# Prefetching the residual input rows in the graph-expert stage through a four-tile ring kept in the idle staging buffer

A Trainium2 kernel in raw Bass, reviewed for correctness before it was run.

## The reference

~~~python
import numpy as np
import jax
import jax.numpy as jnp
def _softmax(x, axis=-1):
    return jax.nn.softmax(x, axis=axis)
def _gelu(x):
    return jax.nn.gelu(x, approximate=True)
def _silu(x):
    return jax.nn.silu(x)
def _sigmoid(x):
    return jax.nn.sigmoid(x)
def _layernorm(x, axis=-1, eps=1e-05):
    m = jnp.mean(x, axis=axis, keepdims=True)
    v = jnp.var(x, axis=axis, keepdims=True)
    return (x - m) / jnp.sqrt(v + eps)
def _scatter_add(tgt, idx, src, axis=0):
    return tgt.at[idx].add(src)
def _segment_sum(src, seg, n):
    return jax.ops.segment_sum(src, seg, n)
kernel_name = 'mk_gps_d1_gnn_r8_096f5d'
def setup_inputs(seed: int=0):
    np.random.seed(seed)
    _w = jnp.asarray
    def _rec_inputs():
        import jax
        import jax.numpy as jnp
        _gk = jax.random.key(seed)
        x = -0.0003929 + 0.9999 * jax.random.normal(jax.random.fold_in(_gk, 1), (1250, 512), jnp.float32)
        src = jax.random.randint(jax.random.fold_in(_gk, 2), (40000,), 0, 1250, jnp.int32)
        dst = jnp.minimum((1250 * jax.random.uniform(jax.random.fold_in(_gk, 3), (40000,)) ** 2.0).astype(jnp.int32), 9999)
        _o = jnp.argsort(dst, stable=True)
        src = src[_o]
        dst = dst[_o]
        return (x, src, dst)
    x, src, dst = _rec_inputs()
    def _L0_gnn_setup():
        import jax, jax.numpy as jnp
        import numpy as np
        N_NODES = 4096
        N_EDGES = 32768
        D = 512
        NUM_EXPERTS = 4
        TOP_K = 2
        LAYERS = 2
        key = jax.random.key(seed)
        ks = jax.random.split(key, 8)
        x = jax.random.normal(ks[0], (N_NODES, D), dtype=jnp.float32)
        edge_index = jax.random.randint(ks[1], (2, N_EDGES), 0, N_NODES, dtype=jnp.int64)
        s = 1.0 / np.sqrt(D)
        gate_W = jax.random.uniform(ks[2], (D, NUM_EXPERTS), jnp.float32, -s, s)
        gate_b = jax.random.uniform(ks[3], (NUM_EXPERTS,), jnp.float32, -s, s)
        Wl = jax.random.uniform(ks[4], (NUM_EXPERTS, LAYERS, D, D), jnp.float32, -s, s)
        bl = jax.random.uniform(ks[5], (NUM_EXPERTS, LAYERS, D), jnp.float32, -s, s)
        Wr = jax.random.uniform(ks[6], (NUM_EXPERTS, LAYERS, D, D), jnp.float32, -s, s)
        return {'x': x, 'gate_W': gate_W, 'gate_b': gate_b, 'Wl': Wl, 'bl': bl, 'Wr': Wr, 'edge_index': edge_index}
    _L0_gnn_all = _L0_gnn_setup()
    _L0_gnn_in = {k: v for k, v in _L0_gnn_all.items() if k in ('gate_W', 'gate_b', 'Wl', 'bl', 'Wr')}
    del _L0_gnn_all
    def _L0_mix_setup():
        import jax, jax.numpy as jnp
        import numpy as np
        DEPTH, DIM, HEADS, DIM_HEAD, NBF, MULT = (2, 512, 8, 64, 256, 4)
        INNER = HEADS * DIM_HEAD
        def layernorm(x, g, b, eps=1e-05):
            mu = jnp.mean(x, axis=-1, keepdims=True)
            var = jnp.mean((x - mu) ** 2, axis=-1, keepdims=True)
            return (x - mu) * jax.lax.rsqrt(var + eps) * g + b
        def softmax_kernel(data, proj, is_query, eps=0.0001):
            d = data.shape[-1]
            normalizer = d ** (-0.25)
            ratio = proj.shape[0] ** (-0.5)
            data_dash = jnp.einsum('bhnd,md->bhnm', data * normalizer, proj)
            diag = jnp.sum(data ** 2, axis=-1, keepdims=True) * 0.5 * normalizer ** 2
            if is_query:
                m = jnp.max(data_dash, axis=-1, keepdims=True)
            else:
                m = jnp.max(data_dash, axis=(-2, -1), keepdims=True)
            m = jax.lax.stop_gradient(m)
            return ratio * (jnp.exp(data_dash - diag - m) + eps)
        key = jax.random.key(seed)
        ks = jax.random.split(key, 16)
        s = 0.02
        B, N = (4, 1024)
        inp = {'x': jax.random.normal(ks[0], (B, N, DIM), jnp.float32), 'ln1_g': jnp.ones((DEPTH, DIM), jnp.float32), 'ln1_b': jnp.zeros((DEPTH, DIM), jnp.float32), 'ln2_g': jnp.ones((DEPTH, DIM), jnp.float32), 'ln2_b': jnp.zeros((DEPTH, DIM), jnp.float32), 'Wq': jax.random.normal(ks[1], (DEPTH, DIM, INNER), jnp.float32) * s, 'bq': jnp.zeros((DEPTH, INNER), jnp.float32), 'Wk': jax.random.normal(ks[2], (DEPTH, DIM, INNER), jnp.float32) * s, 'bk': jnp.zeros((DEPTH, INNER), jnp.float32), 'Wv': jax.random.normal(ks[3], (DEPTH, DIM, INNER), jnp.float32) * s, 'bv': jnp.zeros((DEPTH, INNER), jnp.float32), 'Wo': jax.random.normal(ks[4], (DEPTH, INNER, DIM), jnp.float32) * s, 'bo': jnp.zeros((DEPTH, DIM), jnp.float32), 'proj': jax.random.normal(ks[5], (DEPTH, NBF, DIM_HEAD), jnp.float32), 'W1': jax.random.normal(ks[6], (DEPTH, DIM, DIM * MULT), jnp.float32) * s, 'b1': jnp.zeros((DEPTH, DIM * MULT), jnp.float32), 'W2': jax.random.normal(ks[7], (DEPTH, DIM * MULT, DIM), jnp.float32) * s, 'b2': jnp.zeros((DEPTH, DIM), jnp.float32)}
        return inp
    _L0_mix_all = _L0_mix_setup()
    _L0_mix_in = {k: v for k, v in _L0_mix_all.items() if k in ('ln1_g', 'ln1_b', 'ln2_g', 'ln2_b', 'Wq', 'bq', 'Wk', 'bk', 'Wv', 'bv', 'Wo', 'bo', 'proj', 'W1', 'b1', 'W2', 'b2')}
    del _L0_mix_all
    def _L0_ffn_setup():
        import jax, jax.numpy as jnp
        import numpy as np
        MARK_AX = 0
        OPCODE_BASE = 16
        OP_SHL = OPCODE_BASE + 23
        OP_SHR = OPCODE_BASE + 24
        ALU_LO = 64
        ALU_HI = 80
        AX_CARRY_LO = 96
        OUTPUT_LO = 128
        OUTPUT_HI = 144
        B, SEQ, D = (8, 4096, 512)
        key = jax.random.key(seed)
        ks = jax.random.split(key, 6)
        x = jax.random.uniform(ks[0], (B, SEQ, D), dtype=jnp.float32) * 0.4
        mark = (jax.random.uniform(ks[1], (B, SEQ)) < 0.75).astype(jnp.float32)
        op_sel = jax.random.randint(ks[2], (B, SEQ), 0, 3)
        lo = jax.random.randint(ks[3], (B, SEQ), 0, 16)
        hi = jax.random.randint(ks[4], (B, SEQ), 0, 16)
        sa = jax.random.randint(ks[5], (B, SEQ), 0, 16)
        oh = lambda idx: jax.nn.one_hot(idx, 16, dtype=jnp.float32)
        x = x.at[..., MARK_AX].set(mark)
        x = x.at[..., OP_SHL].set((op_sel == 1).astype(jnp.float32))
        x = x.at[..., OP_SHR].set((op_sel == 2).astype(jnp.float32))
        x = x.at[..., ALU_LO:ALU_LO + 16].set(oh(lo))
        x = x.at[..., ALU_HI:ALU_HI + 16].set(oh(hi))
        x = x.at[..., AX_CARRY_LO:AX_CARRY_LO + 16].set(oh(sa))
        return {'x_bd': x}
    _L0_ffn_all = _L0_ffn_setup()
    _L0_ffn_in = {k: v for k, v in _L0_ffn_all.items() if k in ()}
    del _L0_ffn_all
    return {'x': x, 'src': src, 'dst': dst, 'L0_gnn_gate_W': _L0_gnn_in['gate_W'], 'L0_gnn_gate_b': _L0_gnn_in['gate_b'], 'L0_gnn_Wl': _L0_gnn_in['Wl'], 'L0_gnn_bl': _L0_gnn_in['bl'], 'L0_gnn_Wr': _L0_gnn_in['Wr'], 'L0_mix_ln1_g': _L0_mix_in['ln1_g'], 'L0_mix_ln1_b': _L0_mix_in['ln1_b'], 'L0_mix_ln2_g': _L0_mix_in['ln2_g'], 'L0_mix_ln2_b': _L0_mix_in['ln2_b'], 'L0_mix_Wq': _L0_mix_in['Wq'], 'L0_mix_bq': _L0_mix_in['bq'], 'L0_mix_Wk': _L0_mix_in['Wk'], 'L0_mix_bk': _L0_mix_in['bk'], 'L0_mix_Wv': _L0_mix_in['Wv'], 'L0_mix_bv': _L0_mix_in['bv'], 'L0_mix_Wo': _L0_mix_in['Wo'], 'L0_mix_bo': _L0_mix_in['bo'], 'L0_mix_proj': _L0_mix_in['proj'], 'L0_mix_W1': _L0_mix_in['W1'], 'L0_mix_b1': _L0_mix_in['b1'], 'L0_mix_W2': _L0_mix_in['W2'], 'L0_mix_b2': _L0_mix_in['b2']}
def reference(x, src, dst, L0_gnn_gate_W, L0_gnn_gate_b, L0_gnn_Wl, L0_gnn_bl, L0_gnn_Wr, L0_mix_ln1_g, L0_mix_ln1_b, L0_mix_ln2_g, L0_mix_ln2_b, L0_mix_Wq, L0_mix_bq, L0_mix_Wk, L0_mix_bk, L0_mix_Wv, L0_mix_bv, L0_mix_Wo, L0_mix_bo, L0_mix_proj, L0_mix_W1, L0_mix_b1, L0_mix_W2, L0_mix_b2):
    import jax
    import jax.numpy as jnp
    def _L0_gnn_ref(x, gate_W, gate_b, Wl, bl, Wr, edge_index):
        import jax, jax.numpy as jnp
        import numpy as np
        N_NODES = 4096
        N_EDGES = 32768
        D = 512
        NUM_EXPERTS = 4
        TOP_K = 2
        LAYERS = 2
        n = x.shape[0]
        src, dst = (edge_index[0], edge_index[1])
        gates = jax.nn.softmax(x @ gate_W + gate_b, axis=-1)
        top_v, top_i = jax.lax.top_k(gates, TOP_K)
        deg = jax.ops.segment_sum(jnp.ones((src.shape[0],), x.dtype), dst, num_segments=n)
        inv_deg = jnp.where(deg > 0, 1.0 / jnp.maximum(deg, 1.0), 0.0)[:, None]
        def sage_conv(h, W_l, b_l, W_r):
            aggr = jax.ops.segment_sum(h[src], dst, num_segments=n) * inv_deg
            return aggr @ W_l + b_l + h @ W_r
        expert_outs = []
        for e in range(NUM_EXPERTS):
            h = x
            for l in range(LAYERS):
                h = sage_conv(h, Wl[e, l], bl[e, l], Wr[e, l])
                h = jax.nn.relu(h)
            expert_outs.append(h)
        expert_outputs = jnp.stack(expert_outs, axis=1)
        sel = jnp.take_along_axis(expert_outputs, top_i[:, :, None], axis=1)
        out = jnp.sum(sel * top_v[:, :, None], axis=1)
        return out
    def _L0_mix_ref(x, ln1_g, ln1_b, ln2_g, ln2_b, Wq, bq, Wk, bk, Wv, bv, Wo, bo, proj, W1, b1, W2, b2):
        import jax, jax.numpy as jnp
        import numpy as np
        DEPTH, DIM, HEADS, DIM_HEAD, NBF, MULT = (2, 512, 8, 64, 256, 4)
        INNER = HEADS * DIM_HEAD
        def layernorm(x, g, b, eps=1e-05):
            mu = jnp.mean(x, axis=-1, keepdims=True)
            var = jnp.mean((x - mu) ** 2, axis=-1, keepdims=True)
            return (x - mu) * jax.lax.rsqrt(var + eps) * g + b
        def softmax_kernel(data, proj, is_query, eps=0.0001):
            d = data.shape[-1]
            normalizer = d ** (-0.25)
            ratio = proj.shape[0] ** (-0.5)
            data_dash = jnp.einsum('bhnd,md->bhnm', data * normalizer, proj)
            diag = jnp.sum(data ** 2, axis=-1, keepdims=True) * 0.5 * normalizer ** 2
            if is_query:
                m = jnp.max(data_dash, axis=-1, keepdims=True)
            else:
                m = jnp.max(data_dash, axis=(-2, -1), keepdims=True)
            m = jax.lax.stop_gradient(m)
            return ratio * (jnp.exp(data_dash - diag - m) + eps)
        B, N, D = x.shape
        for i in range(DEPTH):
            y = layernorm(x, ln1_g[i], ln1_b[i])
            q = (y @ Wq[i] + bq[i]).reshape(B, N, HEADS, DIM_HEAD).transpose(0, 2, 1, 3)
            k = (y @ Wk[i] + bk[i]).reshape(B, N, HEADS, DIM_HEAD).transpose(0, 2, 1, 3)
            v = (y @ Wv[i] + bv[i]).reshape(B, N, HEADS, DIM_HEAD).transpose(0, 2, 1, 3)
            qp = softmax_kernel(q, proj[i], True)
            kp = softmax_kernel(k, proj[i], False)
            k_sum = kp.sum(axis=2)
            d_inv = 1.0 / jnp.einsum('bhnm,bhm->bhn', qp, k_sum)
            ctx = jnp.einsum('bhnm,bhnd->bhmd', kp, v)
            o = jnp.einsum('bhmd,bhnm,bhn->bhnd', ctx, qp, d_inv)
            o = o.transpose(0, 2, 1, 3).reshape(B, N, INNER)
            x = x + o @ Wo[i] + bo[i]
            y = layernorm(x, ln2_g[i], ln2_b[i])
            h = jax.nn.gelu(y @ W1[i] + b1[i], approximate=False)
            x = x + h @ W2[i] + b2[i]
        return x
    def _L0_ffn_ref(x_bd):
        import jax, jax.numpy as jnp
        import numpy as np
        MARK_AX = 0
        OPCODE_BASE = 16
        OP_SHL = OPCODE_BASE + 23
        OP_SHR = OPCODE_BASE + 24
        ALU_LO = 64
        ALU_HI = 80
        AX_CARRY_LO = 96
        OUTPUT_LO = 128
        OUTPUT_HI = 144
        B, SEQ, D = (8, 4096, 512)
        hot = x_bd > 0.5
        first16 = lambda off: jnp.argmax(hot[..., off:off + 16], axis=-1).astype(jnp.int32)
        lo = first16(ALU_LO)
        hi = first16(ALU_HI)
        sa = first16(AX_CARRY_LO)
        val = lo + 16 * hi
        shl = jnp.left_shift(val, sa) & 255
        shr = jnp.right_shift(val, sa)
        mark = hot[..., MARK_AX]
        is_shl = hot[..., OP_SHL]
        is_shr = jnp.logical_and(hot[..., OP_SHR], jnp.logical_not(is_shl))
        act_shl = jnp.logical_and(mark, is_shl)
        act_shr = jnp.logical_and(mark, is_shr)
        active = jnp.logical_or(act_shl, act_shr)
        res = jnp.where(act_shl, shl, jnp.where(act_shr, shr, 0))
        res = jnp.clip(res, 0, 255)
        rlo = res & 15
        rhi = res >> 4
        amp = 2.0 * active.astype(x_bd.dtype)
        add_lo = amp[..., None] * jax.nn.one_hot(rlo, 16, dtype=x_bd.dtype)
        add_hi = amp[..., None] * jax.nn.one_hot(rhi, 16, dtype=x_bd.dtype)
        out = x_bd.at[..., OUTPUT_LO:OUTPUT_LO + 16].add(add_lo)
        out = out.at[..., OUTPUT_HI:OUTPUT_HI + 16].add(add_hi)
        return out
    edge_index = jnp.stack([src, dst])
    xn = _layernorm(x, axis=-1)
    x = x + _L0_gnn_ref(xn, L0_gnn_gate_W, L0_gnn_gate_b, L0_gnn_Wl, L0_gnn_bl, L0_gnn_Wr, edge_index) + _L0_mix_ref(xn[None], L0_mix_ln1_g, L0_mix_ln1_b, L0_mix_ln2_g, L0_mix_ln2_b, L0_mix_Wq, L0_mix_bq, L0_mix_Wk, L0_mix_bk, L0_mix_Wv, L0_mix_bv, L0_mix_Wo, L0_mix_bo, L0_mix_proj, L0_mix_W1, L0_mix_b1, L0_mix_W2, L0_mix_b2)[0]
    x = x + _L0_ffn_ref(_layernorm(x, axis=-1)[None])[0]
    return x
_drawn_inputs = setup_inputs
def setup_inputs(seed=0):
    import zlib
    import numpy as np
    out = dict(_drawn_inputs(seed))
    spreads = {'L0_mix_ln1_g': (1.0, 0.6),
     'L0_mix_ln1_b': (0.0, 0.55),
     'L0_mix_ln2_g': (1.0, 0.2),
     'L0_mix_ln2_b': (0.0, 0.464),
     'L0_mix_bq': (0.0, 0.8),
     'L0_mix_bk': (0.0, 0.8),
     'L0_mix_bv': (0.0, 0.1),
     'L0_mix_bo': (0.0, 0.1),
     'L0_mix_b1': (0.0, 0.1),
     'L0_mix_b2': (0.0, 0.1)}
    factors = {'L0_gnn_gate_b': 8.0,
     'L0_gnn_bl': 8.0,
     'L0_mix_Wq': 8.0,
     'L0_mix_Wk': 8.0,
     'L0_mix_proj': 8.0}
    for name, (base, spread) in spreads.items():
        noise = np.random.default_rng([zlib.crc32(name.encode()), seed]).standard_normal(out[name].shape)
        drawn = base * np.exp(spread * noise) if base else spread * noise
        out[name] = jnp.asarray(drawn.astype(out[name].dtype))
    for name, factor in factors.items():
        out[name] = (out[name] * factor).astype(out[name].dtype)
    return out
~~~

## The kernel before

This version passed the check below.

Parts that the change does not touch are left out, as marked.

~~~python
from contextlib import ExitStack
import numpy as np
import concourse.bass as bass
from concourse import mybir
F32 = mybir.dt.float32
F32R = mybir.dt.float32r
F16 = mybir.dt.float16
BF16 = mybir.dt.bfloat16
I32 = mybir.dt.int32
ACT = mybir.ActivationFunctionType
ALU = mybir.AluOpType
X = mybir.AxisListType.X
MAX_REDUCE = bass.bass_isa.ReduceOp.max
N, D, E = 1250, 512, 40000
T = 10
P = N // T
ROWS = 128
EVEN = 112
K = D // 128
CHUNKS = ((0, 500), (500, 500), (1000, 250))
GROUPS3 = ((0, 4), (4, 8), (8, 10))
CE = 125
NC = E // CE
CQ, CR = 4, NC // 4
DG = 50
NG = N // DG
GW = DG * T
ROUND = 1.5 * 2 ** 23
BANKS = 5
SPAN = 2 * P
PIECES = N // SPAN
assert BANKS * DG == SPAN
HALF = 5
ROUND_CHUNKS = 2 * HALF
ROW_BLOCK_BITS = 4
ROW_BLOCK = 1 << ROW_BLOCK_BITS
ROW_BLOCKS_DVE = 10
LO_BITS, LOOP_BITS = 9, 5
assert NC % ROUND_CHUNKS == 0 and NC % ROW_BLOCK == 0 and NC < 1 << LO_BITS and NC // ROUND_CHUNKS <= 1 << LOOP_BITS
assert NC // ROUND_CHUNKS * NG << (LO_BITS + LOOP_BITS) < 1 << 24 and NG % BANKS == 0
EXPERTS = 4
DEPTH, HEADS, DH, M = 2, 8, 64, 256
PAIRS = HEADS // 2
VW = DH + 1
V_BYTES = T * HEADS * VW * 4
FF = 2048
FT = FF // 128
NORM = float(DH) ** -0.25
FEATURE_EPS = 1e-4
LN_EPS = 1e-5
XN, MEAN = 0, 1
LAND = 2
EXACT_COUNTS = 1 << 12
# ... lines 54 to 71 left out
def stage_index_and_count(nc, m, x, src, dst, xn_dram, adj_dram):
    LO, TURNS_LESS = (1 << LO_BITS) - 1, (1 << LOOP_BITS) - 1
    GROUP_TURNS = NG // BANKS
    ROW_BLOCKS = NC // ROW_BLOCK
    with ExitStack() as ctx:
        def sb(name, shape, dt=F32):
            return ctx.enter_context(nc.sbuf_tensor(name, shape, dt))
        def sem(name):
            return ctx.enter_context(nc.semaphore(name))
# ... lines 81 to 84 left out
        EDGES = -(-CQ * CE * 4 // 64) * 64
# ... lines 86 to 90 left out
        hot_i = early("hot_i", [P, GW], I32, 7 * EDGES)
        assert 7 * EDGES + GW * 4 <= K * N * 4 and T * D * 4 <= 3 * T * SPAN * 4
        st = sb("st0", [P, T, 6])
        mv = sb("mv0", [P, T, 2])
# ... lines 95 to 112 left out
        zeros = sb("zeros", [CE, GW], BF16)
        x_loaded = [sem("x_loaded0"), sem("x_loaded1")]
        edges_loaded, consts_made = sem("edges_loaded"), sem("consts_made")
        var_ready, std_made, xn_ready, xn_turned, xnT_copied = (
# ... lines 117 to 127 left out
        H = T // 2
        with nc.Block() as block:
            @block.sync
            def _(sp):
                for n, a in enumerate((src, dst)):
                    sp.dma_start(edge_i[:, n], a.rearrange("(q r e) -> r q e", q=CQ, e=CE)).then_inc(edges_loaded, 16)
                for h in range(2):
                    for p0, p1 in ((0, EVEN), (EVEN, P)):
                        sp.dma_start(x_in[p0:p1, h * H:(h + 1) * H, :], xv[p0:p1, h * H:(h + 1) * H, :]).then_inc(x_loaded[h], 16)
                sp.wait_ge(zeroed, 1)
                for n in range(PIECES):
                    sp.dma_start(adj_dram[n, P:ROWS], zeros[0:ROWS - P].bitcast(F32).unsqueeze(1).to_broadcast([ROWS - P, T, SPAN])).then_inc(xn_stored, 16)
                sp.wait_ge(xn_ready, T)
                for p0, p1 in ((0, EVEN), (EVEN, P)):
                    sp.dma_start(xn_dram[p0:p1], m.xn[p0:p1]).then_inc(xn_stored, 16)
                sp.wait_ge(xn_stored, 32 + 16 * PIECES)
            @block.gpsimd
# ... lines 145 to 197 left out
            def _(vec):
# ... lines 199 to 284 left out
                for h in range(2):
                    vec.wait_ge(x_loaded[h], 32)
                emit_norm_stats(nc, vec, std_made, var_ready, 1, x_in, st, mv, rstd, std)
                for t in range(T):
# ... lines 289 to 332 left out
def stage_gates_and_first_sum(nc, m, gate_W, gate_b, adj_dram, Wl, Wr):
    with ExitStack() as ctx:
        def sb(name, shape, dt=F32):
            return ctx.enter_context(nc.sbuf_tensor(name, shape, dt))
        def sem(name):
            return ctx.enter_context(nc.semaphore(name))
# ... lines 339 to 352 left out
        top_all = sb("top_all", [1, 1])
        assert nc.sbuf_base <= m.at_landing
        gate_loaded = sem("gate_loaded")
        gate_rows_ready = sem("gate_rows_ready")
# ... lines 357 to 367 left out
        GATES_AT = 64
        SUMS = [(f, chunk) for f in range(K) for chunk in CHUNKS]
        RING = 4
        with nc.Block() as block:
            @block.sync
            def _(sp):
                sp.dma_start(gw[:], gate_W.rearrange("(k p) e -> p k e", p=128)).then_inc(gate_loaded, 16)
                sp.dma_start(gb[:], gate_b.partition_broadcast(P)).then_inc(gate_loaded, 16)
                for n in range(PIECES):
                    for p0, p1 in ((0, EVEN), (EVEN, P)):
                        sp.dma_start(adj_dram[n, p0:p1], m.adjT[p0:p1, n]).then_inc(adj_stored, 16)
                for n, W in enumerate((Wl, Wr)):
                    sp.dma_start(m.landing[:, n], W[0, 0].rearrange("(k p) n -> p k n", p=128)).then_inc(m.landed[n], 16)
# ... lines 381 to 469 left out
                    vec.wait_ge(gate_exp, 1)
                    nc.vector.tensor_reduce(total[:], lg[:], X, ALU.add)
                    vec.drain()
                    nc.vector.reciprocal(total[:], total[:])
                    vec.drain()
                    for e in range(EXPERTS):
                        nc.vector.tensor_tensor(gates[:, e, :], lg[:, :, e], total[:], ALU.mult)
                    vec.drain()
                    for e in range(EXPERTS):
                        rest = [f for f in range(EXPERTS) if f != e]
                        for f in rest:
                            nc.vector.tensor_tensor(beats[:, f, :], gates[:, f, :], gates[:, e, :], ALU.is_ge if f < e else ALU.is_gt)
                        vec.drain()
                        nc.vector.tensor_tensor(rank[:, e, :], beats[:, rest[0], :], beats[:, rest[1], :], ALU.add)
                        vec.drain()
                        nc.vector.tensor_tensor(rank[:, e, :], rank[:, e, :], beats[:, rest[2], :], ALU.add)
                        vec.drain()
                        nc.vector.scalar_tensor_tensor(m.gate[:, e, :], rank[:, e, :], 1.5, gates[:, e, :], ALU.is_lt, ALU.mult)
                for n, (f, (c0, cn)) in enumerate(SUMS):
                    if n == RING:
                        gates_and_ranks()
                    vec.wait_ge(sums_ready, n + 1)
                    if n >= 2:
                        vec.wait_ge(mean_low, n - 1)
                    nc.vector.tensor_tensor(mean[:, n % 2, 0:cn], m.ps[:, 4 + n % RING, 0:cn], inv_row[:, c0:c0 + cn],
                                            ALU.mult).then_inc(mean_ready, 1)
def emit_split_product(nc, out, lhs, rhs, first, last):
    lhs_high, lhs_low = lhs
    rhs_high, rhs_low = rhs
    nc.tensor.matmul(out, lhs_high, rhs_high, start=first, stop=False)
    nc.tensor.matmul(out, lhs_high, rhs_low, start=False, stop=False)
    return nc.tensor.matmul(out, lhs_low, rhs_high, start=False, stop=last)
def stage_experts(nc, m, x, Wl, bl, Wr, xn_dram, adj_dram, g_dram, u_dram, gnn_dram):
    G_RING, U_RING = 4, 3
    NC3 = len(CHUNKS)
    HN = K * NC3
    LAST = EXPERTS - 1
    ORDER = (("first", 0), ("first", 1), ("second", 0), ("first", 2), ("second", 1), ("second", 2))
    with ExitStack() as ctx:
        def sb(name, shape, dt=F32):
            return ctx.enter_context(nc.sbuf_tensor(name, shape, dt))
        def sem(name):
            return ctx.enter_context(nc.semaphore(name))
        tmp = sb("h_exact", [128, 2, CHUNKS[0][1]])
        staged_rows = sb("staged", [ROWS, 2, 2, D])
        staged = staged_rows[0:P]
        bl1_rows = sb("bl1_rows", [EXPERTS * K, 128])
        bl1 = sb("bl1", [128, EXPERTS * K])
        bl2 = sb("bl2", [P, D])
        BLOCK_BYTES, G_BYTES = K * D * 4, T * D * 4
        at_h = -(-nc.sbuf_base // 64) * 64
        at_g = at_h + 2 * 2 * K * CHUNKS[0][1] * 4
        at_w1 = at_g + 4 * BLOCK_BYTES
        at_land = at_w1 + 4 * BLOCK_BYTES
        assert at_land <= m.at_landing
        at_land = m.at_landing
        at_w1 = at_land - 4 * BLOCK_BYTES
        at_g = at_w1 - 4 * BLOCK_BYTES
        assert at_g + 4 * G_BYTES <= at_land + LAND * BLOCK_BYTES and 2 * G_BYTES >= 4 * BLOCK_BYTES
        def place(name, shape, dt, offset):
            return nc.alloc_sbuf_tensor_at(name, shape, dt, offset=offset)
        hT = place("hT", [128, 2, 2, K, CHUNKS[0][1]], F32R, at_h)
        w2 = place("w2", [128, 2, 2, K, D], F32R, at_g)
        w1 = place("w1", [128, 2, 2, K, D], F32R, at_w1)
        landing = m.landing
        adj_rows = place("adj", [ROWS, PIECES, T, SPAN], F32R, m.at_parts)
        adj = adj_rows[0:P]
        at_acc = m.at_parts + -(-T * N * 4 // 64) * 64
        acc = place("acc", [P, T, D], F32, at_acc)
        g_rows = place("g_in", [ROWS, G_RING, D], F32, at_acc + G_BYTES)
        g_in = g_rows[0:P]
        assert at_acc + G_BYTES + G_RING * D * 4 <= m.at_parts + 4 * K * N * 4
        g = [place(f"g{n}", [P, 2, T, D], F32R, at_g + (1 - n) * 2 * G_BYTES) for n in range(2)]
        u_rows = place("u_in", [ROWS, U_RING, D], F32, at_h)
        u_in = u_rows[0:P]
        o = place("o_gnn", [P, 2, D], F32, at_h + U_RING * D * 4)
        m.at_xm = at_h + (U_RING + 2) * D * 4
        xm_rows = place("xm", [ROWS, T, D], F32, m.at_xm)
        m.xm = xm_rows[0:P]
        m.at_mix = m.at_xm + T * D * 4
        at_kp = m.at_mix + V_BYTES + T * D * 4
        m.mix_landing = place("mix_landing", [128, K, D], F32, at_kp + 4 * K * D * 4)
        assert at_kp + 4 * K * D * 4 >= at_g + 2 * G_BYTES
        x_row_tile = place("x_tile", [ROWS, D], F32, m.at_xm + T * D * 4)
        x_tile = x_row_tile[0:P]
        assert m.at_xm + T * D * 4 + D * 4 <= at_g
        bl1_loaded, bl1_turned, bl1_ready, bl2_loaded, bl2_used = (
            sem("bl1_loaded"), sem("bl1_turned"), sem("bl1_ready"), sem("bl2_loaded"), sem("bl2_used"))
        landed = m.landed
        w_high, w_split = sem("e_high"), sem("e_split")
        h_summed, h_exact, h_high, h_low = sem("h_summed"), sem("h_exact_ready"), sem("h_high"), sem("h_low")
        g_summed, g_staged, u_summed, u_staged = sem("g_summed"), sem("g_staged"), sem("u_summed"), sem("u_staged")
        g_stored = [sem("g_stored0"), sem("g_stored1")]
        u_stored = [sem("u_stored0"), sem("u_stored1")]
        staged_cleared = sem("staged_cleared")
        adj_loaded, x_loaded = [sem(f"adj_loaded{n}") for n in range(PIECES)], sem("x_loaded")
        g_loaded = [sem(f"g_loaded{n}") for n in range(G_RING)]
        u_loaded = [sem(f"u_loaded{n}") for n in range(U_RING)]
        g_high, g_low, out_summed, out_read, out_added = (
            sem("g_high"), sem("g_low"), sem("out_summed"), sem("out_read"), sem("out_added"))
        TILES = [range(*c) for c in GROUPS3]
        G_AFTER = {4: (4,), 5: (5,), 6: (6, 7), 7: (8, 9)}
        SPLIT_AFTER = {4: (0, 1), 5: (2, 3), 6: (4,), 7: (5, 6), 8: (7, 8), 9: (9,)}
        G_AHEAD = 2
        with nc.Block() as block:
            @block.sync
            def _(sp):
                def load_block(n):
                    W, layer = (Wl, Wr)[n % 2], n // 2 % 2
                    if n >= LAND:
                        sp.wait_ge(w_split, n - LAND + 1)
                    sp.dma_start(landing[:, n % LAND], W[n // 4, layer].rearrange("(k p) n -> p k n", p=128)).then_inc(landed[n % LAND], 16)
                def store(e, c):
                    for t in TILES[c]:
                        store_tile(e, t)
                def store_tile(e, t):
                    if True:
                        sp.wait_ge(g_staged, e * T + t + 1 + 2)
                        sp.dma_start(g_dram[e, t], staged_rows[:, t % 2, 0]).then_inc(g_stored[t % 2], 16)
                        sp.wait_ge(u_staged, e * T + t + 1 + 2)
                        sp.dma_start(u_dram[e, t], staged_rows[:, t % 2, 1]).then_inc(u_stored[t % 2], 16)
                def load_counts(n):
                    sp.dma_start(adj_rows[:, n].bitcast(F32), adj_dram[n]).then_inc(adj_loaded[n], 16)
                def load_g(e, t):
                    n = e * T + t
                    if n >= G_RING:
                        sp.wait_ge(g_low, n - G_RING + 1)
                    sp.dma_start(g_rows[:, n % G_RING], g_dram[e, t]).then_inc(g_loaded[n % G_RING], 16)
                def load_u(e, t):
                    n = e * T + t
                    if n >= U_RING:
                        sp.wait_ge(out_added, n - U_RING + 1)
                    sp.dma_start(u_rows[:, n % U_RING], u_dram[e, t]).then_inc(u_loaded[n % U_RING], 16)
                def load_x(t):
                    if t:
                        sp.wait_ge(out_added, 1 * T + t)
                    for p0, p1 in ((0, EVEN), (EVEN, P)):
                        sp.dma_start(x_tile[p0:p1], x[t * P + p0:t * P + p1]).then_inc(x_loaded, 16)
                def load_columns():
                    at = 0
                    for c in m.mixer_cols:
                        n = DEPTH * c.shape[1] // 128
                        sp.dma_start(m.col_rows[at:at + n, :], c.rearrange("l (k p) -> (l k) p", p=128)).then_inc(m.cols_loaded, 16)
                        at += n
                for e in range(EXPERTS):
                    sp.dma_start(bl1_rows[e * K:(e + 1) * K, :], bl[e, 0].rearrange("(k p) -> k p", p=128)).then_inc(bl1_loaded, 16)
                load_block(2)
                load_block(3)
                for e in range(EXPERTS):
                    if e:
                        sp.wait_ge(bl2_used, e)
                    sp.dma_start(bl2[:], bl[e, 1].partition_broadcast(P)).then_inc(bl2_loaded, 16)
                    if e < LAST:
                        load_block(4 * e + 4)
                        load_block(4 * e + 5)
                    store(e, 0)
                    if e == LAST:
                        sp.wait_ge(h_summed, EXPERTS * HN)
                        for n in range(2):
                            sp.wait_ge(g_stored[n], 16 * (T // 2) + 16)
                        for t in range(G_RING):
                            load_g(0, t)
                        load_counts(0)
                        for t in range(TILES[1][0], T):
                            store_tile(e, t)
                            for n in G_AFTER.get(t, ()):
                                load_g(0, n)
                    else:
                        store(e, 1)
                        load_block(4 * e + 6)
                        load_block(4 * e + 7)
                        store(e, 2)
                for n in range(2):
                    sp.wait_ge(g_stored[n], 16 * (EXPERTS * T // 2) + 16)
                    sp.wait_ge(u_stored[n], 16 * (EXPERTS * T // 2) + 16)
                for e in range(EXPERTS):
                    if e == LAST:
                        sp.wait_ge(out_summed, LAST * T)
                        sp.dma_start(m.mix_landing[:], m.first_mixer_block.rearrange("(k p) n -> p k n", p=128)).then_inc(m.mix_landed, 16)
                    for t in range(T):
                        load_u(e, t)
                        if e == 0 and t % 2 == 0 and t // 2 + 1 < PIECES:
                            load_counts(t // 2 + 1)
                        if e < LAST:
                            for n in range(0 if t == 0 else t + G_AHEAD, min(t + G_AHEAD + 1, T)):
                                load_g(e + 1, n)
                        if e == 1:
                            if t >= 2:
                                load_x(t - 2)
                            if t == 4:
                                load_columns()
                                for p0, p1 in ((0, EVEN), (EVEN, P)):
                                    sp.dma_start(m.xm[p0:p1], xn_dram[p0:p1]).then_inc(m.xm_loaded, 16)
                    if e == 1:
                        for t in range(T - 2, T):
                            load_x(t)
                sp.wait_ge(out_added, EXPERTS * T)
                for p0, p1 in ((0, EVEN), (EVEN, P)):
                    sp.dma_start(gnn_dram[p0:p1], acc[p0:p1]).then_inc(m.gnn_stored, 16)
            @block.tensor
            def _(pe):
                def first_layer(e, c):
                    c0, cn = CHUNKS[c]
                    for f in range(K):
                        n = c * K + f
                        if n >= 4:
                            pe.wait_ge(h_exact, e * HN + (n - 3))
                        for source, wt in ((MEAN, 0), (XN, 1)):
                            for k in range(K):
                                last = emit_split_product(nc, m.ps[:, n % 4, 0:cn],
                                                          [w1[:, wt, h, k, f * 128:(f + 1) * 128] for h in range(2)],
                                                          [m.parts[:, source, h, k, c0:c0 + cn] for h in range(2)],
                                                          wt == 0 and k == 0, wt == 1 and k == K - 1)
                        last.then_inc(h_summed, 1)
                def second_layer(e, c):
                    pe.wait_ge(h_low, e * HN + ((c + 1) * K + 2))
                    for t in TILES[c]:
                        at = (t - TILES[c][0]) * P
                        for wt, free, summed in ((0, g_staged, g_summed), (1, u_staged, u_summed)):
                            pe.wait_ge(free, e * T + (t + 1))
                            for k in range(K):
                                last = emit_split_product(nc, m.ps[out_rows(t, TILES[c][-1]), 4 + t % 2 * 2 + wt, :],
                                                          [hT[:, c % 2, h, k, at:at + (P if t == TILES[c][-1] else 128)] for h in range(2)],
                                                          [w2[:, wt, h, k, :] for h in range(2)], k == 0, k == K - 1)
                            last.then_inc(summed, 1)
                pe.wait_ge(bl1_loaded, EXPERTS * 16)
                nc.tensor.transpose(m.ps[:, 0, 0:EXPERTS * K], bl1_rows[:], m.ident[0:EXPERTS * K, 0:EXPERTS * K]).then_inc(bl1_turned, 1)
                pe.wait_ge(bl1_ready, 1)
                with pe.Fori(0, EXPERTS) as e:
# ... lines 699 to 730 left out
            def _(act):
# ... lines 732 to 745 left out
                def stage_g(e, c, last):
                    for t in TILES[c]:
                        act.wait_ge(g_summed, e * T + (t + 1))
                        act.wait_ge(g_stored[t % 2], e * (16 * T // 2) + 16 * (t // 2 + 1))
                        nc.scalar.activation(staged[:, t % 2, 0], m.ps[0:P, 4 + t % 2 * 2, :], ACT.Copy).then_inc(g_staged, 1)
                        if last:
                            for n in SPLIT_AFTER.get(t, ()):
                                split_g(0, n)
                def split_g(e, t):
                    n = e * T + t
                    act.wait_ge(g_loaded[n % G_RING], 16 * (n // G_RING + 1))
                    nc.scalar.activation(g[e % 2][:, 0, t, :], g_in[:, n % G_RING], ACT.Copy).then_inc(g_high, 1)
                def expert(e, last):
                    weight_high(2, e)
# ... lines 760 to 784 left out
            def _(pool):
# ... lines 786 to 792 left out
                def expert(e, last):
# ... lines 794 to 801 left out
                    if not last:
                        weight_low(4, e)
                        weight_low(5, e)
                pool.memset(staged_rows[96:ROWS], 0.0).then_inc(staged_cleared, 1)
                pool.sem_inc(h_low, 2)
                pool.wait_ge(w_split, 2)
# ... lines 808 to 810 left out
                for e in range(EXPERTS):
                    for t in range(T):
                        n = e * T + t
                        pool.wait_ge(g_high, n + 1)
                        pool.tensor_tensor(g[e % 2][:, 1, t, :], g_in[:, n % G_RING], g[e % 2][:, 0, t, :].bitcast(F32),
                                           ALU.subtract).then_inc(g_low, 1)
            @block.vector
            def _(vec):
# ... lines 819 to 824 left out
                vec.sem_inc(u_staged, 2)
                vec.sem_inc(u_stored[0], 16)
                vec.sem_inc(u_stored[1], 16)
                with vec.Fori(0, EXPERTS) as e:
                    for layer, c in ORDER:
                        c0, cn = CHUNKS[c]
                        if layer == "first":
                            for f in range(K):
                                n = c * K + f
                                vec.wait_ge(h_exact, e * HN + (n + 1))
                                nc.vector.tensor_copy(hT[:, c % 2, 0, f, 0:cn], tmp[:, n % 2, 0:cn]).then_inc(h_high, 1)
                        else:
                            if c == 0:
                                vec.wait_ge(bl2_loaded, e * 16 + 16)
                            for t in TILES[c]:
                                vec.wait_ge(u_summed, e * T + (t + 1))
                                vec.wait_ge(u_stored[t % 2], e * (16 * T // 2) + 16 * (t // 2 + 1))
                                nc.vector.tensor_tensor(staged[:, t % 2, 1], m.ps[0:P, 4 + t % 2 * 2 + 1, :], bl2[:], ALU.add)\
                                    .then_inc(u_staged, 1)
                    vec.drain().then_inc(bl2_used, 1)
                vec.sem_inc(out_read, 2)
                for e in range(EXPERTS):
                    for t in range(T):
                        n = e * T + t
                        vec.wait_ge(out_summed, n + 1)
                        vec.wait_ge(u_loaded[n % U_RING], 16 * (n // U_RING + 1))
                        nc.vector.scalar_tensor_tensor(o[:, t % 2, :], m.ps[0:P, t % 2, :], m.inv_col[:, t:t + 1], u_in[:, n % U_RING],
                                                       ALU.mult, ALU.add).then_inc(out_read, 1)
                        vec.drain()
                        last = nc.vector.tensor_scalar(o[:, t % 2, :] if e else acc[:, t, :], o[:, t % 2, :], 0.0, m.gate[:, e, t:t + 1], ALU.max, ALU.mult)
                        if e == 1:
                            vec.drain()
                            vec.wait_ge(x_loaded, 32 * (t + 1))
                            nc.vector.tensor_tensor(o[:, t % 2, :], o[:, t % 2, :], x_tile[:], ALU.add)
                        if e:
                            vec.drain()
                            last = nc.vector.tensor_tensor(acc[:, t, :], acc[:, t, :], o[:, t % 2, :], ALU.add)
                        last.then_inc(out_added, 1)
                        if e == LAST - 1:
                            if t == 0:
                                vec.wait_ge(m.xm_loaded, 32)
                            nc.vector.bn_stats(m.mixer_stats[:, t, :], m.xm[:, t, :])
def stage_mixer(nc, m, w, gnn_dram, qk_dram):
    WK, WQ, WV, WO = range(4)
    SIDES = ((WK, 1), (WQ, 0))
    QUARTERS = FF // D
    BLOCKS = 4 + 2 * QUARTERS
    W1 = [4 + 2 * b for b in range(QUARTERS)]
    W2 = [5 + 2 * b for b in range(QUARTERS)]
    SLOT = [0, 1, 0, 0] + [1, 2, 3, 0] * (QUARTERS // 2)
    OUT_TILES = 512 // (2 * VW)
    CW = 6 * K + FT
    xm = m.xm
    with ExitStack() as ctx:
        def sb(name, shape, dt=F32):
            return ctx.enter_context(nc.sbuf_tensor(name, shape, dt))
        def sem(name):
            return ctx.enter_context(nc.semaphore(name))
        qp = sb("qp", [P, 2, 2 * M])
        qpT = sb("qpT", [128, 2, 4 * P])
        tmp = qpT
        context = sb("context", [128, 2, 4, VW])
        proj = sb("proj", [128, 2, 2, DH])
        projT = sb("projT", [128, 2, M], F32R)
        col_rows = m.col_rows
        all_cols = sb("all_cols", [128, DEPTH * CW])
        layer_cols = sb("layer_cols", [128, CW])
# ... lines 892 to 910 left out
        SLOT_BYTES, KP_BYTES = 2 * K * D * 4, T * D * 4
# ... lines 912 to 915 left out
        at_kp = at_o + KP_BYTES
        assert at_qk + 2 * K * N * 4 <= m.at_xm and at_kp + 2 * KP_BYTES <= nc.sbuf_top
        assert 2 * SLOT_BYTES + K * D * 4 <= 2 * KP_BYTES and 2 * SLOT_BYTES <= V_BYTES + KP_BYTES and SLOT_BYTES <= V_BYTES
        def place(name, shape, dt, offset):
            return nc.alloc_sbuf_tensor_at(name, shape, dt, offset=offset)
        yT = place("yT", [128, 2, K, N], F32R, at_y)
        m.gnn = place("gnn", [P, T, D], F32, at_y)
        STACK_BYTES = -(-2 * N * 4 // 32) * 32
        k_stack = [place(f"k_stack{n}", [128, 2, N], F32R, at_qk + n * STACK_BYTES) for n in range(2)]
        q_stack = [place(f"q_stack{n}", [128, 2, N], F32R, at_qk + (2 + n) * STACK_BYTES) for n in range(2)]
        qk_parts = place("qk_parts", [128, K, 2, CHUNKS[0][1]], F32R, at_qk + 2 * STACK_BYTES)
        qk_tmp = place("qk_tmp", [128, 2, CHUNKS[0][1]], F32, at_qk + 2 * STACK_BYTES + 2 * K * CHUNKS[0][1] * 4)
        v_sum = place("v_sum", [P, HEADS, DH], F32, at_kp + 2 * KP_BYTES)
        assert at_kp + 2 * KP_BYTES + D * 4 <= nc.sbuf_top
        assert at_qk + 4 * STACK_BYTES <= m.at_xm and (2 * K + 2) * CHUNKS[0][1] * 4 <= 2 * STACK_BYTES and 2 * K * N * 4 <= 2 * KP_BYTES
        hT = place("hidT", [128, 2, K, N], F32R, at_qk)
        kp = [place(f"kp{n}", [P, T, D], F32, at) for n, at in enumerate((at_o, at_kp + KP_BYTES, at_y, at_y + KP_BYTES))]
        landing = m.mix_landing
        v = place("v", [P, T, HEADS, VW], F32, at_v)
        o = place("o", [P, T, D], F32, at_o)
        z = o
        SQ_RING, SQ_LAG = 4, 2
        square = place("square", [128, 2, CHUNKS[0][1]], F32, at_v)
        square_parts = place("square_parts", [128, SQ_RING, 2, CHUNKS[0][1]], F32R, at_v + 2 * CHUNKS[0][1] * 4)
        halves = place("halves", [128, 2 * PAIRS, 4 * PAIRS], F32R, at_kp + 2 * KP_BYTES + D * 4)
        assert (2 + 2 * SQ_RING) * CHUNKS[0][1] * 4 <= V_BYTES and at_kp + 2 * KP_BYTES + D * 4 + 8 * PAIRS * PAIRS * 4 <= nc.sbuf_top
        slots = [place(f"wslot{n}", [128, 2, K, D], F32R, (at_kp if n < 2 else at_v) + n % 2 * SLOT_BYTES) for n in range(4)]
        rows_loaded, proj_loaded = sem("rows_loaded"), sem("proj_loaded")
        w_landed, w_high, w_split = m.mix_landed, sem("w_high"), sem("w_split")
# ... lines 945 to 963 left out
        TURNS = [(k, g) for g in GROUPS3 for k in range(K)]
        G = len(TURNS)
        NQ = K * len(CHUNKS)
        NT = PAIRS * T
        HQ = K * len(CHUNKS)
        SPLITS = 2 * G + QUARTERS * HQ
# ... lines 970 to 973 left out
        FT_ALL = QUARTERS * T
        def stored(side, i):
            return 64 * (i * 2 * len(CHUNKS) + (side + 1) * len(CHUNKS) + 1)
        EARLY = 2
        FIRST_KEY = NQ + 4
        KEYS_IN_QK = [[(0, n - FIRST_KEY)] if n >= FIRST_KEY else [] for n in range(2 * NQ)]
        LATE = T - (2 * NQ - FIRST_KEY)
        KEYS_IN_V = {(0, 2 * n + 1): [(0, T - LATE + n)] for n in range(LATE)}
# ... lines 982 to 989 left out
        WEIGH_AT, WEIGHED_FIRST = 6, 6
        CONTEXT_TILES = {7: (0, 1, 2), 8: (3, 4, 5, 6), 9: (7,)}
        WEIGHED = T - WEIGHED_FIRST + 1 + PAIRS - 1
        def weighed(i, j, t):
            return i * WEIGHED + (max(t - WEIGHED_FIRST + 1, 0) + 1 if j == 0 else T - WEIGHED_FIRST + 1 + j)
        DIAG_BANK, V_BANK, TURNED_BANK = (3, 2, 1), (4, 5), 2
        DIAG_STEPS = 2 * NQ + 1
        DIAG_COPIES = len(CHUNKS) + 1
# ... lines 998 to 1003 left out
        CONTEXT_AT = [3, 5, 7, 9]
        OUT_GROUPS = [(t, min(t + OUT_TILES, T)) for t in range(0, T, OUT_TILES)]
        NOG = PAIRS * len(OUT_GROUPS)
        with nc.Block() as block:
            @block.sync
            def _(sp):
# ... lines 1010 to 1067 left out
                sp.wait_ge(m.gnn_stored, 32)
                for p0, p1 in ((0, EVEN), (EVEN, P)):
                    sp.dma_start(m.gnn[p0:p1], gnn_dram[p0:p1]).then_inc(m.gnn_loaded, 16)
            @block.tensor
            def _(pe):
# ... lines 1073 to 1687 left out
def stage_shift_unit(nc, m, out):
    MARK, SHL, SHR, LO, DIGITS, OUT = 0, 39, 40, 64, 16, 128
    WIDE = OUT + 2 * DIGITS
    with ExitStack() as ctx:
        def sb(name, shape, dt=F32):
            return ctx.enter_context(nc.sbuf_tensor(name, shape, dt))
        def sem(name):
            return ctx.enter_context(nc.semaphore(name))
        y = m.xm
        ln = nc.alloc_sbuf_tensor_at("ln", [P, T, D], F32, offset=m.at_xm + T * D * 4)
        st = sb("st2", [P, T, 6])
        mv = sb("mv2", [P, T, 2])
# ... lines 1700 to 1724 left out
        with nc.Block() as block:
            @block.sync
            def _(sp):
                for h in range(2):
                    a, b = h * T // 2, (h + 1) * T // 2
                    sp.wait_ge(wide_ready, b)
                    for p0, p1 in ((0, EVEN), (EVEN, P)):
                        sp.dma_start(ov[p0:p1, a:b, WIDE:], ln[p0:p1, a:b, WIDE:]).then_inc(out_stored, 16)
                sp.wait_ge(narrow_ready, 1)
                for p0, p1 in ((0, EVEN), (EVEN, P)):
                    sp.dma_start(ov[p0:p1, :, 0:WIDE], ln[p0:p1, :, 0:WIDE]).then_inc(out_stored, 16)
                sp.wait_ge(out_stored, 96)
            @block.gpsimd
# ... lines 1738 to 1815 left out
def gps_block(nc, a, out):
    xn_dram = nc.dram_tensor("xn_dram", [P, T, D], F32, kind="Internal").ap()
    adj_dram = nc.dram_tensor("adj_dram", [PIECES, ROWS, T, SPAN], F32, kind="Internal").ap()
    g_dram = nc.dram_tensor("g_dram", [EXPERTS, T, ROWS, D], F32, kind="Internal").ap()
    u_dram = nc.dram_tensor("u_dram", [EXPERTS, T, ROWS, D], F32, kind="Internal").ap()
    gnn_dram = nc.dram_tensor("gnn_dram", [P, T, D], F32, kind="Internal").ap()
    qk_dram = nc.dram_tensor("qk_dram", [2, HEADS, 128, N], F32, kind="Internal").ap()
    with ExitStack() as ctx:
        ctx.enter_context(nc.allow_non_contiguous_dma(reason="bias vectors, one feature per partition"))
        def sb(name, shape, dt=F32):
            return ctx.enter_context(nc.sbuf_tensor(name, shape, dt))
        m = OnChip()
        m.ps = ctx.enter_context(nc.psum_tensor("ps", [128, 8, 512], F32))
# ... lines 1829 to 1834 left out
        m.landed = [ctx.enter_context(nc.semaphore(f"landed{n}")) for n in range(LAND)]
        m.mixer_cols = [a["L0_mix_" + c] for c in ("ln1_g", "ln1_b", "ln2_g", "ln2_b", "bq", "bk", "b1")]
        m.first_mixer_block = a["L0_mix_Wk"][0]
        m.mix_landed = ctx.enter_context(nc.semaphore("mix_landed"))
        m.cols_loaded = ctx.enter_context(nc.semaphore("cols_loaded"))
        m.mixer_stats = sb("mixer_stats", [P, T, 6])
        m.col_rows = sb("col_rows", [DEPTH * (6 * K + FT), 128])
        m.gnn_stored = ctx.enter_context(nc.semaphore("gnn_stored"))
        m.gnn_loaded = ctx.enter_context(nc.semaphore("gnn_loaded"))
        m.xm_loaded = ctx.enter_context(nc.semaphore("xm_loaded"))
        m.at_landing = nc.sbuf_top // 32 * 32 - LAND * K * D * 4
        m.landing = nc.alloc_sbuf_tensor_at("landing_blocks", [128, LAND, K, D], F32, offset=m.at_landing)
        with ExitStack() as graph:
            def gsb(name, shape, dt=F32):
                return graph.enter_context(nc.sbuf_tensor(name, shape, dt))
            m.at_parts = -(-nc.sbuf_base // 32) * 32
            m.parts = gsb("parts", [128, 2, 2, K, N], F32R)
            with ExitStack() as counting:
                def csb(name, shape, dt=F32):
                    return counting.enter_context(nc.sbuf_tensor(name, shape, dt))
                m.at_adjT = -(-nc.sbuf_base // 32) * 32
                m.adjT_rows = csb("adjT", [ROWS, PIECES, T, SPAN])
                m.adjT = m.adjT_rows[0:P]
                m.at_xnT = -(-nc.sbuf_base // 32) * 32
                m.xnT = csb("xnT", [128, K, N])
                m.xn_rows = csb("xn", [ROWS, T, D])
                m.xn = m.xn_rows[0:P]
                m.src_rowT = csb("src_rowT", [CE, NC])
# ... lines 1863 to 1872 left out
_INS = ["x", "src", "dst", "L0_gnn_gate_W", "L0_gnn_gate_b", "L0_gnn_Wl", "L0_gnn_bl", "L0_gnn_Wr", "L0_mix_ln1_g", "L0_mix_ln1_b",
        "L0_mix_ln2_g", "L0_mix_ln2_b", "L0_mix_Wq", "L0_mix_bq", "L0_mix_Wk", "L0_mix_bk", "L0_mix_Wv", "L0_mix_bv",
        "L0_mix_Wo", "L0_mix_bo", "L0_mix_proj", "L0_mix_W1", "L0_mix_b1", "L0_mix_W2", "L0_mix_b2"]
def kernel(**inputs):
# ... lines 1877 to 1880 left out
    for name in _INS:
        arr = np.ascontiguousarray(inputs[name])
        arrays["in_" + name] = arr
        args[name] = nc.dram_tensor("in_" + name, arr.shape, mybir.dt.from_np(arr.dtype), kind="ExternalInput").ap()
    out = nc.dram_tensor("out", (N, D), F32, kind="ExternalOutput").ap()
# ... lines 1886 to 1889 left out
~~~

## The change

The output pass of the graph experts adds one tile of the input `x` to the result of expert 1 for each of the ten row tiles. Until now a single `x_tile` buffer held that data, so each load waited for the previous tile to be consumed. The change drops the buffer and reuses `staged`, which is idle once the `g` and `u` rows have been stored, as a ring of four tiles. The first four loads go out during the last four tiles of expert 0, and the rest run ahead of their use during expert 1.

~~~diff
--- before.py
+++ after.py
@@ -499,9 +499,9 @@
     nc.tensor.matmul(out, lhs_high, rhs_high, start=first, stop=False)
     nc.tensor.matmul(out, lhs_high, rhs_low, start=False, stop=False)
     return nc.tensor.matmul(out, lhs_low, rhs_high, start=False, stop=last)
 def stage_experts(nc, m, x, Wl, bl, Wr, xn_dram, adj_dram, g_dram, u_dram, gnn_dram):
-    G_RING, U_RING = 4, 3
+    G_RING, U_RING, X_RING = 4, 3, 4
     NC3 = len(CHUNKS)
     HN = K * NC3
     LAST = EXPERTS - 1
     ORDER = (("first", 0), ("first", 1), ("second", 0), ("first", 2), ("second", 1), ("second", 2))
@@ -549,11 +549,11 @@
         m.at_mix = m.at_xm + T * D * 4
         at_kp = m.at_mix + V_BYTES + T * D * 4
         m.mix_landing = place("mix_landing", [128, K, D], F32, at_kp + 4 * K * D * 4)
         assert at_kp + 4 * K * D * 4 >= at_g + 2 * G_BYTES
-        x_row_tile = place("x_tile", [ROWS, D], F32, m.at_xm + T * D * 4)
-        x_tile = x_row_tile[0:P]
-        assert m.at_xm + T * D * 4 + D * 4 <= at_g
+        assert m.at_xm + T * D * 4 <= at_g
+        def x_tile(t):
+            return staged[:, t // 2 % 2, t % 2]
         bl1_loaded, bl1_turned, bl1_ready, bl2_loaded, bl2_used = (
             sem("bl1_loaded"), sem("bl1_turned"), sem("bl1_ready"), sem("bl2_loaded"), sem("bl2_used"))
         landed = m.landed
         w_high, w_split = sem("e_high"), sem("e_split")
@@ -600,12 +600,12 @@
                     if n >= U_RING:
                         sp.wait_ge(out_added, n - U_RING + 1)
                     sp.dma_start(u_rows[:, n % U_RING], u_dram[e, t]).then_inc(u_loaded[n % U_RING], 16)
                 def load_x(t):
-                    if t:
-                        sp.wait_ge(out_added, 1 * T + t)
+                    if t >= X_RING:
+                        sp.wait_ge(out_added, T + t - X_RING + 1)
                     for p0, p1 in ((0, EVEN), (EVEN, P)):
-                        sp.dma_start(x_tile[p0:p1], x[t * P + p0:t * P + p1]).then_inc(x_loaded, 16)
+                        sp.dma_start(x_tile(t)[p0:p1], x[t * P + p0:t * P + p1]).then_inc(x_loaded, 16)
                 def load_columns():
                     at = 0
                     for c in m.mixer_cols:
                         n = DEPTH * c.shape[1] // 128
@@ -652,18 +652,17 @@
                             load_counts(t // 2 + 1)
                         if e < LAST:
                             for n in range(0 if t == 0 else t + G_AHEAD, min(t + G_AHEAD + 1, T)):
                                 load_g(e + 1, n)
+                        if e == 0 and t >= T - X_RING:
+                            load_x(t - (T - X_RING))
                         if e == 1:
-                            if t >= 2:
-                                load_x(t - 2)
+                            if X_RING <= t + 1 < T:
+                                load_x(t + 1)
                             if t == 4:
                                 load_columns()
                                 for p0, p1 in ((0, EVEN), (EVEN, P)):
                                     sp.dma_start(m.xm[p0:p1], xn_dram[p0:p1]).then_inc(m.xm_loaded, 16)
-                    if e == 1:
-                        for t in range(T - 2, T):
-                            load_x(t)
                 sp.wait_ge(out_added, EXPERTS * T)
                 for p0, p1 in ((0, EVEN), (EVEN, P)):
                     sp.dma_start(gnn_dram[p0:p1], acc[p0:p1]).then_inc(m.gnn_stored, 16)
             @block.tensor
@@ -854,9 +853,9 @@
                         last = nc.vector.tensor_scalar(o[:, t % 2, :] if e else acc[:, t, :], o[:, t % 2, :], 0.0, m.gate[:, e, t:t + 1], ALU.max, ALU.mult)
                         if e == 1:
                             vec.drain()
                             vec.wait_ge(x_loaded, 32 * (t + 1))
-                            nc.vector.tensor_tensor(o[:, t % 2, :], o[:, t % 2, :], x_tile[:], ALU.add)
+                            nc.vector.tensor_tensor(o[:, t % 2, :], o[:, t % 2, :], x_tile(t), ALU.add)
                         if e:
                             vec.drain()
                             last = nc.vector.tensor_tensor(acc[:, t, :], acc[:, t, :], o[:, t % 2, :], ALU.add)
                         last.then_inc(out_added, 1)
~~~

## The check

The check is the build for the chip, then a run in the instruction-level simulator with its race detector on. The run must end, and the outputs must be finite and agree with the reference within bounds. The ways it can end:

A. it passes
B. a data race: two accesses to the same memory (SBUF, PSUM or DRAM) that nothing orders, a PSUM bank conflict among them
C. a semaphore race: a wait that different increments can meet, or an increment or clear that is not ordered with a wait and can change what the wait sees
D. deadlock or hang: instructions wait on each other for ever, whether the build finds the cycle, the simulator stops, or the run times out
E. NaN or inf turns up in an output or on the way
F. wrong values: finite, but they differ from the reference by more than the check allows
G. a read of memory that was never written or still holds another tile's data, or an access out of bounds
H. the build refuses the kernel: no space, an operand or instruction that the hardware rules do not allow, or a check of the builder such as low-precision accumulation
I. the chip stops the program with an error

## The review, before the run

**Slots.** `staged[:, t // 2 % 2, t % 2]` gives (0,0), (0,1), (1,0), (1,1) for t = 0..3 and repeats with period 4. Each slot is `[P, D]`, the same shape as the old tile, and both DVE inputs start at partition 0. Safe.

**Old contents of `staged`.** ScalarE and VectorE write it and the sync queue stores it to `g_dram` and `u_dram`. Before the output loop, sync runs `sp.wait_ge(g_stored[n], 16 * (EXPERTS * T // 2) + 16)` and the same for `u_stored`. That is 336 on each semaphore: a seed of 16 plus 20 stores of 16. Every store, and so every staged write, is finished before the first `load_x`. Safe.

**Reuse of a slot.** `load_x(t)` for t >= 4 waits for `out_added >= T + t - X_RING + 1`. Expert 1's tile t-4 brings `out_added` to T + (t-4) + 1, the same number. That increment sits on the `acc` add, which follows the x add with a `vec.drain()` between. Safe.

**Number of loads.** Tiles 0..3 go out at e = 0, t = 6..9. Tiles 4..9 go out at e = 1, t = 3..8. That is ten tiles and twenty DMAs, so `x_loaded` ends at 320, and the last wait is 32 * 10. The counts agree.

**Deadlock.** At e = 1, iteration t, `load_x(t + 1)` waits for `out_added >= T + t - 2`. `load_u(1, t)` in the same iteration already waited for 10 + t - 2, so nothing new blocks. Tile t+1 is issued before VectorE needs it. The queued `load_g` waits concern the split of g, and nothing visible there depends on a later x tile.

**Space.** Removing the placed tile only frees bytes, and the assertion was adjusted to match. `x` is a kernel input that nobody writes.

**The completion semaphore, the place that deserves the least trust.** All x DMAs increment one semaphore, `x_loaded`. VectorE tells tiles apart only by value: `vec.wait_ge(x_loaded, 32 * (t + 1))`.

In the old code, `load_x(t)` waited for `out_added >= T + t`. VectorE reaches that only after its own wait for `32 * t`. At most one tile, two DMAs, could therefore be in flight, and the value 32 * (t+1) meant exactly that tile.

The new code lets four tiles, eight DMAs, be in flight on that semaphore. Nothing on the sync engine between `load_x(0)` and `load_x(3)` waits for `x_loaded`. The `load_u` waits between them concern expert 0's `out_added`.

Take the wait for 32 at e = 1, t = 0. The intended increments are 16 from rows 0..111 of tile 0 and 16 from rows 112..124. The small second DMAs of tiles 0 and 1 also make 32. Partial counts from several DMAs can mix in the same way.

Order of issue on one queue does not help. The Trainium skill's page "DMA: Bandwidth & Descriptors" says completion is not FIFO per issuing engine, and that two in-flight DMAs sharing a semaphore can pass a wait early. It asks for one semaphore per in-flight slot.

The neighbouring rings follow that rule: `g_loaded` has `G_RING` semaphores, `u_loaded` has `U_RING`, and `adj_loaded` has one per piece. `x_loaded` stayed a single semaphore while its ring grew to four.

A race detector should object to a wait that different increments can meet. It might instead report an unordered DMA write and VectorE read of `staged`. If it modelled one queue as completing in order, the kernel would pass, since the arithmetic is unchanged.

Chances: A 9%, B 13%, C 71%, D 2%, E 1%, F 1%, G 2%, H 1%, I 0%.

Forecast: C

## The result

The version failed with a semaphore race.

~~~text
SemaphoreRace: DVE (I-6965) waits for semaphore $168 x_loaded >= 32, which can be met by SP (I-3859) (incremented it to 32) and also by SP (I-3873) (incremented it to 128): on hardware the wait may pass after either.
~~~

## The repair

A later version passed the same check. Against the failing version:

~~~diff
--- before.py
+++ after.py
@@ -556,19 +556,19 @@
         bl1_loaded, bl1_turned, bl1_ready, bl2_loaded, bl2_used = (
             sem("bl1_loaded"), sem("bl1_turned"), sem("bl1_ready"), sem("bl2_loaded"), sem("bl2_used"))
         landed = m.landed
         w_high, w_split = sem("e_high"), sem("e_split")
         h_summed, h_exact, h_high, h_low = sem("h_summed"), sem("h_exact_ready"), sem("h_high"), sem("h_low")
         g_summed, g_staged, u_summed, u_staged = sem("g_summed"), sem("g_staged"), sem("u_summed"), sem("u_staged")
         g_stored = [sem("g_stored0"), sem("g_stored1")]
         u_stored = [sem("u_stored0"), sem("u_stored1")]
         staged_cleared = sem("staged_cleared")
-        adj_loaded, x_loaded = [sem(f"adj_loaded{n}") for n in range(PIECES)], sem("x_loaded")
+        adj_loaded, x_loaded = [sem(f"adj_loaded{n}") for n in range(PIECES)], [sem(f"x_loaded{n}") for n in range(X_RING)]
         g_loaded = [sem(f"g_loaded{n}") for n in range(G_RING)]
         u_loaded = [sem(f"u_loaded{n}") for n in range(U_RING)]
         g_high, g_low, out_summed, out_read, out_added = (
             sem("g_high"), sem("g_low"), sem("out_summed"), sem("out_read"), sem("out_added"))
         TILES = [range(*c) for c in GROUPS3]
         G_AFTER = {4: (4,), 5: (5,), 6: (6, 7), 7: (8, 9)}
         SPLIT_AFTER = {4: (0, 1), 5: (2, 3), 6: (4,), 7: (5, 6), 8: (7, 8), 9: (9,)}
         G_AHEAD = 2
         with nc.Block() as block:
@@ -598,19 +598,19 @@
                 def load_u(e, t):
                     n = e * T + t
                     if n >= U_RING:
                         sp.wait_ge(out_added, n - U_RING + 1)
                     sp.dma_start(u_rows[:, n % U_RING], u_dram[e, t]).then_inc(u_loaded[n % U_RING], 16)
                 def load_x(t):
                     if t >= X_RING:
                         sp.wait_ge(out_added, T + t - X_RING + 1)
                     for p0, p1 in ((0, EVEN), (EVEN, P)):
-                        sp.dma_start(x_tile(t)[p0:p1], x[t * P + p0:t * P + p1]).then_inc(x_loaded, 16)
+                        sp.dma_start(x_tile(t)[p0:p1], x[t * P + p0:t * P + p1]).then_inc(x_loaded[t % X_RING], 16)
                 def load_columns():
                     at = 0
                     for c in m.mixer_cols:
                         n = DEPTH * c.shape[1] // 128
                         sp.dma_start(m.col_rows[at:at + n, :], c.rearrange("l (k p) -> (l k) p", p=128)).then_inc(m.cols_loaded, 16)
                         at += n
                 for e in range(EXPERTS):
                     sp.dma_start(bl1_rows[e * K:(e + 1) * K, :], bl[e, 0].rearrange("(k p) -> k p", p=128)).then_inc(bl1_loaded, 16)
                 load_block(2)
@@ -847,19 +847,19 @@
                         n = e * T + t
                         vec.wait_ge(out_summed, n + 1)
                         vec.wait_ge(u_loaded[n % U_RING], 16 * (n // U_RING + 1))
                         nc.vector.scalar_tensor_tensor(o[:, t % 2, :], m.ps[0:P, t % 2, :], m.inv_col[:, t:t + 1], u_in[:, n % U_RING],
                                                        ALU.mult, ALU.add).then_inc(out_read, 1)
                         vec.drain()
                         last = nc.vector.tensor_scalar(o[:, t % 2, :] if e else acc[:, t, :], o[:, t % 2, :], 0.0, m.gate[:, e, t:t + 1], ALU.max, ALU.mult)
                         if e == 1:
                             vec.drain()
-                            vec.wait_ge(x_loaded, 32 * (t + 1))
+                            vec.wait_ge(x_loaded[t % X_RING], 32 * (t // X_RING + 1))
                             nc.vector.tensor_tensor(o[:, t % 2, :], o[:, t % 2, :], x_tile(t), ALU.add)
                         if e:
                             vec.drain()
                             last = nc.vector.tensor_tensor(acc[:, t, :], acc[:, t, :], o[:, t % 2, :], ALU.add)
                         last.then_inc(out_added, 1)
                         if e == LAST - 1:
                             if t == 0:
                                 vec.wait_ge(m.xm_loaded, 32)
                             nc.vector.bn_stats(m.mixer_stats[:, t, :], m.xm[:, t, :])
~~~

## Why

**Fault.** The change widened the x buffer to a ring of four tiles but left one completion semaphore for the whole ring. Every load still ended in `.then_inc(x_loaded, 16)`, twice per tile, for rows 0..111 and 112..124. VectorE still told tiles apart by a running total: `vec.wait_ge(x_loaded, 32 * (t + 1))`.

That total was sound before. `load_x(t)` waited for `out_added` to reach T + t, so expert 1 had finished tile t-1. VectorE gets there only after its own wait on `x_loaded` for tile t-1. Only the two DMAs of tile t could then be in flight on `x_loaded`, and both were needed to reach the value.

**Order of events.** After the change, tiles 0..3 are issued at e = 0, t = 6..9. `if t >= X_RING:` gives them no wait. The sync engine's other waits in that stretch are in `load_u`, on `out_added` for expert 0, and in `load_g`, on `g_low`. None depends on `x_loaded`.

Four tiles of two DMAs make eight, and 8 * 16 = 128. Tile 4 cannot add to that before the first wait, because `load_x(4)` needs `out_added` of 11, which VectorE reaches only after finishing expert 1's tile 0.

The wait for 32 is the trip e = 1, t = 0. Before it, VectorE waits on `u_loaded` for `load_u(1, 0)`, which the sync engine issues after `load_x(3)`. All eight x DMAs have therefore been issued by then.

The tool names two of these increments, one that brought the semaphore to 32 and one that brought it to 128. If the values follow issue order, they are the second DMAs of tiles 0 and 3. Nothing orders them against each other, so reaching 32 does not show that tile 0 has landed.

**Repair.** `[sem(f"x_loaded{n}") for n in range(X_RING)]` makes one semaphore per slot. `.then_inc(x_loaded[t % X_RING], 16)` and `vec.wait_ge(x_loaded[t % X_RING], 32 * (t // X_RING + 1))` use it.

The next load on the same semaphore is tile t+4, which waits for `out_added` of T + t + 1. That is after VectorE waited for tile t and read it. Each semaphore again has only one tile's two DMAs in flight, and 32 more requires both in full. The totals fit: slots 0 and 1 carry three tiles and end at 96; slots 2 and 3 carry two and end at 64. Tile 9 waits on slot 1 for 96.

This cures the fault rather than silencing the check, because each wait value can now be met only by the loads it is meant for.

**Not involved.** The slot choice in `x_tile`, the reuse of `staged`, the wait `T + t - X_RING + 1`, the earlier issue points and the removed placed tile are all unchanged in the repair, which passed. Two DMAs sharing a semaphore within one tile is also harmless, since the wait needs both.

**Not settled.** The message shows one pair at the first wait. The printed result does not say whether later waits would also have been reported, or why the increment to 128 was chosen over the others between.

## On a chip

Harm on a chip is not shown here: the Trainium skill's page "DMA: Bandwidth & Descriptors" says completion is not FIFO per issuing engine and that a wait on a semaphore shared by DMAs in flight can pass before the earlier one has landed, but VectorE first waits on `u_loaded` for `load_u(1, t)`, which the sync engine issues after `load_x(t)`. Tile 0 is issued well ahead of its use, so an early pass may be rare; this was not run on a chip.

## The review in hindsight

The review named the cause and the right letter. The deciding step was to compare how many DMAs could be in flight on `x_loaded` before and after the change: "At most one tile, two DMAs, could therefore be in flight" against "four tiles, eight DMAs". It then checked that nothing on the sync engine between `load_x(0)` and `load_x(3)` waits for `x_loaded`, and picked out the wait for 32 at e = 1, t = 0, which is the wait in the message.

The comparison with `g_loaded`, `u_loaded` and `adj_loaded` pointed to the form the repair took. The slots, the reuse wait and the number of loads that it found in order were left unchanged by the repair, which passed; the semaphore totals were not.

Its example paired the small DMAs of tiles 0 and 1, while the tool named the increment to 128.

## What to carry to other kernels

When a single buffer becomes a ring, count the DMAs that can be in flight on its completion semaphore as well as the slots. A running total that counts up to one transfer shows that it has landed only if no later transfer on that semaphore can be issued before then. If several can be in flight, use one semaphore per slot and count turns of the ring, as the repair does, and check that a slot's next load is held until its last one has been waited for and read; issue order on one queue is no substitute.
